# One-time weight setup (absolute sums, ternary quantisation, folded constants) spread across the prologue pieces on ScalarE, VectorE and TensorE, with the setup waits moved later

A Trainium2 kernel in raw Bass, reviewed for correctness before it was run.

## The reference

~~~python
import numpy as np
import jax
import jax.numpy as jnp
def _softmax(x, axis=-1):
    return jax.nn.softmax(x, axis=axis)
def _gelu(x):
    return jax.nn.gelu(x, approximate=True)
def _silu(x):
    return jax.nn.silu(x)
def _sigmoid(x):
    return jax.nn.sigmoid(x)
def _layernorm(x, axis=-1, eps=1e-05):
    m = jnp.mean(x, axis=axis, keepdims=True)
    v = jnp.var(x, axis=axis, keepdims=True)
    return (x - m) / jnp.sqrt(v + eps)
def _scatter_add(tgt, idx, src, axis=0):
    return tgt.at[idx].add(src)
def _segment_sum(src, seg, n):
    return jax.ops.segment_sum(src, seg, n)
kernel_name = 'mk_prb_d1_jaxref_r4_ee1492'
def setup_inputs(seed: int=0):
    np.random.seed(seed)
    _w = jnp.asarray
    def _L0_attn_setup():
        import jax, jax.numpy as jnp
        import numpy as np
        D_MODEL = 256
        NUM_HEADS = 16
        HEAD_DIM = D_MODEL // NUM_HEADS
        LN_EPS = 1e-05
        def _layernorm(x, gamma, beta):
            mu = jnp.mean(x, axis=-1, keepdims=True)
            var = jnp.mean(jnp.square(x - mu), axis=-1, keepdims=True)
            return (x - mu) * jax.lax.rsqrt(var + LN_EPS) * gamma + beta
        key = jax.random.key(seed)
        ks = jax.random.split(key, 7)
        B, S, D = (2, 512, D_MODEL)
        x = jax.random.normal(ks[0], (B, S, D), dtype=jnp.float32)
        lim1 = 1.0 / np.sqrt(D)
        W1 = jax.random.uniform(ks[1], (D, 4 * D), minval=-lim1, maxval=lim1, dtype=jnp.float32)
        b1 = jax.random.uniform(ks[2], (4 * D,), minval=-lim1, maxval=lim1, dtype=jnp.float32)
        W2 = jax.random.uniform(ks[3], (D, D), minval=-lim1, maxval=lim1, dtype=jnp.float32)
        b2 = jax.random.uniform(ks[4], (D,), minval=-lim1, maxval=lim1, dtype=jnp.float32)
        gamma = jnp.ones((D,), dtype=jnp.float32)
        beta = jnp.zeros((D,), dtype=jnp.float32)
        return {'x': x, 'W1': W1, 'b1': b1, 'W2': W2, 'b2': b2, 'gamma': gamma, 'beta': beta}
    _L0_attn_in = _L0_attn_setup()
    def _L0_ffn_setup():
        import jax, jax.numpy as jnp
        import numpy as np
        LN_EPS = 1e-05
        def layer_norm(x, g, b):
            mu = jnp.mean(x, axis=-1, keepdims=True)
            var = jnp.mean(jnp.square(x - mu), axis=-1, keepdims=True)
            return (x - mu) * jax.lax.rsqrt(var + LN_EPS) * g + b
        def ternary_quant(w):
            scale = 1.0 / jnp.clip(jnp.mean(jnp.abs(w)), 1e-05)
            wq = jnp.clip(jnp.round(w * scale), -1.0, 1.0) / scale
            return w + jax.lax.stop_gradient(wq - w)
        key = jax.random.key(seed)
        ks = jax.random.split(key, 3)
        dim, hidden = (256, 1024)
        B, S = (8, 256)
        x = jax.random.normal(ks[0], (B, S, dim), dtype=jnp.float32)
        w1 = jax.random.normal(ks[1], (hidden, dim), dtype=jnp.float32) * 0.02
        w2 = jax.random.normal(ks[2], (dim, hidden), dtype=jnp.float32) * 0.02
        return {'x': x, 'ln1_g': jnp.ones((dim,), jnp.float32), 'ln1_b': jnp.zeros((dim,), jnp.float32), 'w1': w1, 'b1': jnp.zeros((hidden,), jnp.float32), 'ln2_g': jnp.ones((hidden,), jnp.float32), 'ln2_b': jnp.zeros((hidden,), jnp.float32), 'w2': w2, 'b2': jnp.zeros((dim,), jnp.float32)}
    _L0_ffn_in = _L0_ffn_setup()
    _d = {'L0_attn_x': _L0_attn_in['x'], 'L0_attn_W1': _L0_attn_in['W1'], 'L0_attn_b1': _L0_attn_in['b1'], 'L0_attn_W2': _L0_attn_in['W2'], 'L0_attn_b2': _L0_attn_in['b2'], 'L0_attn_gamma': _L0_attn_in['gamma'], 'L0_attn_beta': _L0_attn_in['beta'], 'L0_ffn_ln1_g': _L0_ffn_in['ln1_g'], 'L0_ffn_ln1_b': _L0_ffn_in['ln1_b'], 'L0_ffn_w1': _L0_ffn_in['w1'], 'L0_ffn_b1': _L0_ffn_in['b1'], 'L0_ffn_ln2_g': _L0_ffn_in['ln2_g'], 'L0_ffn_ln2_b': _L0_ffn_in['ln2_b'], 'L0_ffn_w2': _L0_ffn_in['w2'], 'L0_ffn_b2': _L0_ffn_in['b2']}
    _x0 = _d['L0_attn_x']
    _d['L0_attn_x'] = jax.random.normal(jax.random.fold_in(jax.random.key(seed), 1), (8, 1024, 256), dtype=_x0.dtype)
    del _x0
    return _d
def reference(L0_attn_x, L0_attn_W1, L0_attn_b1, L0_attn_W2, L0_attn_b2, L0_attn_gamma, L0_attn_beta, L0_ffn_ln1_g, L0_ffn_ln1_b, L0_ffn_w1, L0_ffn_b1, L0_ffn_ln2_g, L0_ffn_ln2_b, L0_ffn_w2, L0_ffn_b2):
    def _L0_attn_ref(x, W1, b1, W2, b2, gamma, beta):
        import jax, jax.numpy as jnp
        import numpy as np
        D_MODEL = 256
        NUM_HEADS = 16
        HEAD_DIM = D_MODEL // NUM_HEADS
        LN_EPS = 1e-05
        def _layernorm(x, gamma, beta):
            mu = jnp.mean(x, axis=-1, keepdims=True)
            var = jnp.mean(jnp.square(x - mu), axis=-1, keepdims=True)
            return (x - mu) * jax.lax.rsqrt(var + LN_EPS) * gamma + beta
        B, S, D = x.shape
        H, Dh = (NUM_HEADS, HEAD_DIM)
        x_proj = jax.nn.silu(x @ W1 + b1)
        u, v, q, k = jnp.split(x_proj, 4, axis=-1)
        qh = q.reshape(B, S, H, Dh)
        kh = k.reshape(B, S, H, Dh)
        vh = v.reshape(B, S, H, Dh)
        scores = jnp.einsum('bqhd,bkhd->bhqk', qh, kh)
        attn = jax.nn.silu(scores) / S
        av = jnp.einsum('bhqk,bkhd->bqhd', attn, vh).reshape(B, S, D)
        y = _layernorm(av * u, gamma, beta) @ W2 + b2
        return y
    def _L0_ffn_ref(x, ln1_g, ln1_b, w1, b1, ln2_g, ln2_b, w2, b2):
        import jax, jax.numpy as jnp
        import numpy as np
        LN_EPS = 1e-05
        def layer_norm(x, g, b):
            mu = jnp.mean(x, axis=-1, keepdims=True)
            var = jnp.mean(jnp.square(x - mu), axis=-1, keepdims=True)
            return (x - mu) * jax.lax.rsqrt(var + LN_EPS) * g + b
        def ternary_quant(w):
            scale = 1.0 / jnp.clip(jnp.mean(jnp.abs(w)), 1e-05)
            wq = jnp.clip(jnp.round(w * scale), -1.0, 1.0) / scale
            return w + jax.lax.stop_gradient(wq - w)
        h = layer_norm(x, ln1_g, ln1_b)
        h = jnp.einsum('bsd,hd->bsh', h, ternary_quant(w1)) + b1
        h = jax.nn.gelu(h, approximate=False)
        h = layer_norm(h, ln2_g, ln2_b)
        out = jnp.einsum('bsh,dh->bsd', h, ternary_quant(w2)) + b2
        return out
    x = L0_attn_x
    xn = _layernorm(x, axis=-1)
    x = x + _L0_attn_ref(xn, L0_attn_W1, L0_attn_b1, L0_attn_W2, L0_attn_b2, L0_attn_gamma, L0_attn_beta) + _L0_ffn_ref(xn, L0_ffn_ln1_g, L0_ffn_ln1_b, L0_ffn_w1, L0_ffn_b1, L0_ffn_ln2_g, L0_ffn_ln2_b, L0_ffn_w2, L0_ffn_b2)
    return x
_drawn_inputs = setup_inputs
def setup_inputs(seed=0):
    import zlib
    import numpy as np
    out = dict(_drawn_inputs(seed))
    spreads = {'L0_attn_gamma': (1.0, 0.2),
     'L0_attn_beta': (0.0, 0.1),
     'L0_ffn_ln1_g': (1.0, 0.2),
     'L0_ffn_ln1_b': (0.0, 0.1),
     'L0_ffn_b1': (0.0, 0.1),
     'L0_ffn_ln2_g': (1.0, 0.2),
     'L0_ffn_ln2_b': (0.0, 0.1),
     'L0_ffn_b2': (0.0, 0.1)}
    factors = {}
    for name, (base, spread) in spreads.items():
        noise = np.random.default_rng([zlib.crc32(name.encode()), seed]).standard_normal(out[name].shape)
        drawn = base * np.exp(spread * noise) if base else spread * noise
        out[name] = jnp.asarray(drawn.astype(out[name].dtype))
    for name, factor in factors.items():
        out[name] = (out[name] * factor).astype(out[name].dtype)
    return out
~~~

## The kernel before

This version passed the check below.

~~~python
import numpy as np
import concourse.bass as bass
from concourse import mybir
from contextlib import ExitStack
F32 = mybir.dt.float32
F32R = mybir.dt.float32r
BF16 = mybir.dt.bfloat16
ALU = mybir.AluOpType
ACT = mybir.ActivationFunctionType
P = 128
NB, SEQ, D = 8, 1024, 256
HEADS, DH = 16, 16
HID = 1024
EPS = 1e-5
DC = D // P
HC = HID // P
T = SEQ // P
HPC = P // DH
HALF = 512
NH = SEQ // HALF
PAIR = 2 * P
NP = T // 2
PARTS = 3
QROWS = PARTS * DH
KROWS = (PARTS + 2) * DH
GROUPS = DC * NH * 2 * T
PHASE = GROUPS // DC
RUN = 2 * T
ROUND = 1.5 * 2.0 ** 23
SLOTS = {g: [] for g in range(GROUPS)}
def put(slot, kind, *args):
    SLOTS[slot].append((kind, *args))
put(0, "zt", 0), put(0, "zt", 1), put(1, "a", 0), put(2, "zt", 2), put(2, "zt", 3)
put(3, "vs", 1), put(3, "a", 1), put(4, "a", 2), put(5, "a", 3)
put(6, "k", 1, 0), put(7, "q", 1, 0), put(7, "u", 0, 0), put(8, "k", 1, 1), put(8, "u", 0, 1), put(9, "q", 1, 1)
put(10, "u", 1, 0), put(11, "u", 1, 1)
put(9, "hn", 0), put(10, "h", 0), put(11, "hn", 1), put(11, "px")
for _n in range(4):
    put(12 + _n // 2, "f1", _n // 2, _n % 2)
put(14, "h", 1)
GELU = [15, 24, 33, 42]
for _i, s in enumerate(GELU):
    put(s, "gelu", _i)
    if _i < NP - 1:
        for _n in range(4):
            put(s + _n // 2, "f1", 2 * _i + 2 + _n // 2, _n % 2)
    put(s + 1, "ln2", _i), put(s + 3, "nrm2", _i)
    if _i < NP - 2:
        put(s + 6, "hn", _i + 2), put(s + 7, "h", _i + 2)
    if _i != NP - 2:
        put(s + 4, "g", 2 * _i, 0), put(s + 5, "g", 2 * _i, 1), put(s + 7, "f2", 2 * _i)
        put(s + 7, "g", 2 * _i + 1, 0), put(s + 8, "g", 2 * _i + 1, 1), put(s + 9, "f2", 2 * _i + 1)
    else:
        put(s + 5, "g", 2 * _i, 0), put(s + 6, "g", 2 * _i, 1), put(s + 8, "f2", 2 * _i)
        put(s + 9, "g", 2 * _i + 1, 0), put(s + 9, "g", 2 * _i + 1, 1), put(s + 10, "f2", 2 * _i + 1)
put(40, "ln1"), put(50, "xn", 0)
for _i in range(NP):
    if _i < NP - 1:
        put(51 + _i, "xn", _i + 1)
    put(51 + _i, "xt", _i)
put(53, "k", 0, 0), put(54, "q", 0, 0), put(55, "k", 0, 1), put(56, "q", 0, 1)
for _i, s in enumerate((58, 59, 61, 62)):
    put(s, "v", _i)
put(63, "vs", 0)
POST = ("zt", "a")
def is_next(s):
    return s[0] in ("ln1", "xn", "xt", "v") or s[0] in ("k", "q") and s[1] == 0
FILLERS = ("zt", "a", "u", "h", "f1", "g", "f2", "xt", "k", "q", "v")
ORDER = [s for g in range(GROUPS) for s in SLOTS[g]]
PIECES = [s for s in ORDER if s[0] in FILLERS]
POS = {s: n for n, s in enumerate(PIECES)}
NPOST = sum(s[0] in POST for s in PIECES)
NNEXT = sum(is_next(s) for s in PIECES)
NPIECES = len(PIECES)
assert NPIECES % 2 == 0 and NPOST % 2 == 0 and NNEXT % 2 == 0
assert all(POS[s] < NPOST for s in PIECES if s[0] in POST)
assert all(POS[s] >= NPIECES - NNEXT for s in PIECES if is_next(s))
def bank_of(step):
    return POS[step] % 2
def turn_of(body, step):
    n = POS[step] // 2 + 1
    if isinstance(body, int) and body < 0:
        return n - (NPIECES - NNEXT) // 2
    base = body * (NPIECES // 2) + (NNEXT - NPOST) // 2
    if isinstance(body, int) and body == NB:
        base = base - NNEXT // 2
    return base + n
def hybrid_block_kernel(nc, x, W1, b1, b1c, W2, b2, gamc, betc, l1gc, l1bc, w1T, fb1, l2gc, l2bc, w2T, fb2, out):
    xv = x.rearrange("b (p t) d -> b p t d", p=P)
    ov = out.rearrange("b (p t) d -> b p t d", p=P)
    kd = [nc.dram_tensor(f"k_scratch{c}", [HPC, KROWS, SEQ], BF16, kind="Internal").ap() for c in range(DC)]
    qd = [nc.dram_tensor(f"q_scratch{c}", [HPC, QROWS, SEQ], BF16, kind="Internal").ap() for c in range(DC)]
    ctx = ExitStack()
    with ctx:
        top = [nc.sbuf_base + (-nc.sbuf_base) % 64]
        def at(name, shape, dt, offset):
            return nc.alloc_sbuf_tensor_at(name, shape, dt, offset=offset)
        def sb(name, shape, dt):
            offset = top[0]
            size = int(np.prod(shape[1:])) * (2 if dt == BF16 else 4)
            top[0] = offset + size + (-size) % 32
            return at(name, shape, dt, offset)
        QS = sb("QS", [P, HEADS, SEQ], BF16)
        KS = sb("KS", [P, HEADS, SEQ], BF16)
        V = sb("V", [P, T, HEADS // 2, 3 * DH], F32)
        uz_at = top[0]
        uz = sb("uz", [P, DC, SEQ], F32)
        attn_at = top[0]
        attn = sb("attn", [P, 2, 4, HALF], F32)
        W1h = sb("W1h", [P, DC, 4 * D], F32R)
        W1l = sb("W1l", [P, DC, 4 * D], F32R)
        Wq1 = sb("Wq1", [P, DC, HID], F32R)
        Wq2 = sb("Wq2", [P, HC, D], F32R)
        W2c = sb("W2c", [P, DC, D], F32)
        vraw = sb("vraw", [P, T, D], F32)
        xh_at = top[0]
        xh = sb("xh", [P, DC, SEQ], F32R)
        xl = sb("xl", [P, DC, SEQ], F32R)
        hid = at("hid", [P, 4, HID], F32, xh_at)
        hT_at = top[0]
        hTh = sb("hTh", [P, DC, PAIR], F32R)
        hTl = sb("hTl", [P, DC, PAIR], F32R)
        hgh = sb("hgh", [P, 2, HALF], F32R)
        hgl = sb("hgl", [P, 2, HALF], F32R)
        part_at = top[0]
        part = sb("part", [P, T, D], F32)
        xin = sb("xin", [P, T, D], F32)
        fb1b = sb("fb1b", [P, HID], F32)
        kst = sb("kst", [P, PARTS, HALF], BF16)
        qst = sb("qst", [P, PARTS, HALF], BF16)
        qkf = sb("qkf", [P, HALF], F32)
        normed = sb("normed", [P, 2, D], F32)
        tmp = sb("tmp", [P, HALF], F32)
        bvb = sb("bvb", [P, D], F32)
        cst = sb("cst", [P, D], F32)
        ident = sb("ident", [P, P], F32)
        b1s = sb("b1s", [P, 4 * DC], F32)
        gam = sb("gam", [P, DC], F32)
        bet = sb("bet", [P, DC], F32)
        l1g = sb("l1g", [P, DC], F32)
        l1b = sb("l1b", [P, DC], F32)
        l2g = sb("l2g", [P, HC], F32)
        l2b = sb("l2b", [P, HC], F32)
        epst = sb("epst", [P, 2 * T], F32)
        mhalf = sb("mhalf", [P, 2 * T], F32)
        st1 = sb("st1", [P, T, 6], F32)
        mv1 = sb("mv1", [P, T, 2], F32)
        rp1 = sb("rp1", [P, 2 * T], F32)
        rs1 = sb("rs1", [P, 2 * T], F32)
        st2 = sb("st2", [P, 2, 2, 6], F32)
        mv2 = sb("mv2", [P, 2, 2], F32)
        rp2 = sb("rp2", [P, 2], F32)
        rs2 = sb("rs2", [P, 2], F32)
        st3 = sb("st3", [P, 2, 6], F32)
        mv3 = sb("mv3", [P, T, 2], F32)
        rp3 = sb("rp3", [P, 2], F32)
        rs3 = sb("rs3", [P, T], F32)
        asum = sb("asum", [P, 2], F32)
        cm = sb("cm", [P, 2], F32)
        scl = sb("scl", [P, 2], F32)
        cq = sb("cq", [P, 2], F32)
        w1raw = at("w1raw", [P, DC, 4 * D], F32, attn_at)
        wfraw = at("wfraw", [P, DC, HID], F32, attn_at + 4 * DC * 4 * D)
        wsraw = at("wsraw", [P, HC, D], F32, hT_at)
        w2raw = at("w2raw", [P, DC * D], F32, hT_at + 4 * HC * D)
        b2b = at("b2b", [P, D], F32, hT_at + 4 * (HC + DC) * D)
        fb2b = at("fb2b", [P, D], F32, hT_at + 4 * (HC + DC + 1) * D)
        bcasts = at("bcasts", [P, DC + HC, P], F32, uz_at)
        ones = at("ones", [P, P], F32, uz_at + 4 * (DC + HC) * P)
        onesm = at("onesm", [P, P], F32, uz_at + 4 * (DC + HC + 1) * P)
        junk = at("junk", [P, HC * D], F32, part_at)
        w2g = tmp
        SP = ctx.enter_context(nc.psum_tensor("scores", [P, 4, HALF], F32))
        OP = ctx.enter_context(nc.psum_tensor("outs", [P, 2, HALF], F32))
        FP = ctx.enter_context(nc.psum_tensor("fill", [P, 2, HALF], F32))
        def sem(name):
            return ctx.enter_context(nc.semaphore(name))
        s_w1 = sem("w1_loaded")
        s_w1s = sem("w1_split")
        s_b1 = sem("projection_biases_loaded")
        s_wf = sem("wf_loaded")
        s_ws = sem("ws_loaded")
        s_vec = sem("vectors_loaded")
        s_abs = sem("abs_summed")
        s_tot = sem("abs_total")
        s_ident = sem("identity_made")
        s_const = sem("pool_constants")
        s_ones = sem("ones_made")
        s_bc = sem("setup_operands")
        s_cmm = sem("setup_products")
        s_setup = sem("setup_done")
        s_x = sem("x_loaded")
        s_norm = sem("normed_pair")
        s_mv1, s_rs1 = sem("input_moments"), sem("input_rstd")
        s_mv2, s_rs2 = sem("hidden_moments"), sem("hidden_rstd")
        s_mv3, s_rs3 = sem("z_moments"), sem("z_rstd")
        s_fill = [sem("filled0"), sem("filled1")]
        s_evac = [sem("evacuated0"), sem("evacuated1")]
        s_xh = sem("x_high_part")
        s_split = sem("qk_split")
        s_kw = sem("k_parts_written")
        s_qw = sem("q_parts_written")
        s_stack = [sem("stacked0"), sem("stacked1")]
        s_v = sem("v_ready")
        s_score = sem("scores_ready")
        s_silu = sem("attn_ready")
        s_av = sem("av_done")
        s_z = sem("z_ready")
        s_ht = sem("h_split")
        s_gelu = sem("gelu_done")
        s_hn = sem("hidden_normed")
        s_hg = sem("hidden_split")
        s_out = sem("out_written")
        block = ctx.enter_context(nc.Block())
        def wait_filled(eng, b, step):
            eng.wait_ge(s_fill[bank_of(step)], turn_of(b, step))
        def wait_evacuated(eng, b, step):
            eng.wait_ge(s_evac[bank_of(step)], turn_of(b, step))
        def steps(g, first, last):
            for s in SLOTS[g]:
                if first and s[0] in POST or last and (is_next(s) or s == ("vs", 0)):
                    continue
                yield s
        PRO = [s for s in ORDER if is_next(s) or s == ("vs", 0)]
        EPI = [s for s in ORDER if s[0] in POST]
        @block.sync
        def _(sp):
            def load_x(b):
                sp.dma_start(xin[:, :, :], xv[b, :, :, :]).then_inc(s_x, 16)
            def write_parts(b, c):
                if c == 0:
                    sp.wait_ge(s_stack[0], 96 * b)
                    sp.wait_ge(s_stack[1], 96 * b)
                for h in range(NH):
                    cols = slice(h * HALF, (h + 1) * HALF)
                    n = 2 * (NH * c + h)
                    sp.wait_ge(s_split, 8 * b + n + 1)
                    for r in range(PARTS + 2):
                        sp.dma_start(kd[c][:, r * DH:(r + 1) * DH, cols], kst[:, r % PARTS, :]).then_inc(s_kw, 16)
                    sp.wait_ge(s_split, 8 * b + n + 2)
                    for r in range(PARTS):
                        sp.dma_start(qd[c][:, r * DH:(r + 1) * DH, cols], qst[:, r, :]).then_inc(s_qw, 16)
            def load_stack(b, c, reused):
                sp.wait_ge(s_kw, 320 * b + 160 * (c + 1))
                sp.wait_ge(s_qw, 192 * b + 96 * (c + 1))
                if reused:
                    sp.wait_ge(s_score, 2 * GROUPS * (b - 1) + 2 * PHASE * (c + 1))
                heads = slice(c * HPC, (c + 1) * HPC)
                for i, first in enumerate((1, 2, 0)):
                    rows = QROWS if i < 2 else P - 2 * QROWS
                    dst = slice(i * QROWS, i * QROWS + rows)
                    sp.dma_start(KS[dst, heads, :],
                                 kd[c][:, first * DH:first * DH + rows, :].rearrange("h r n -> r h n")).then_inc(s_stack[c], 16)
                    sp.dma_start(QS[dst, heads, :],
                                 qd[c][:, 0:rows, :].rearrange("h r n -> r h n")).then_inc(s_stack[c], 16)
            def store(b):
                for i in range(2):
                    wait_evacuated(sp, b + 1, ("a", 2 * i + 1))
                    ts = slice(i * T // 2, (i + 1) * T // 2)
                    sp.dma_start(ov[b, :, ts, :], part[:, ts, :]).then_inc(s_out, 16)
            def body(b, first=False, last=False):
                if not first:
                    store(b - 1)
                write_parts(b, 1)
                load_stack(b, 1, not first)
                if not last:
                    sp.wait_ge(s_norm, NP + 2 * NP * b + NP)
                    load_x(b + 1)
                    write_parts(b + 1, 0)
                    load_stack(b + 1, 0, True)
            load_x(0)
            sp.dma_start(w1raw[:, :, :], W1.rearrange("(c p) n -> p c n", p=P)).then_inc(s_w1, 16)
            sp.dma_start(b1s[:, :], b1c).then_inc(s_b1, 16)
            sp.dma_start(bvb[:, :], b1[D:2 * D].partition_broadcast(P)).then_inc(s_b1, 16)
            sp.dma_start(wfraw[:, :, :], w1T.rearrange("(c p) n -> p c n", p=P)).then_inc(s_wf, 16)
            sp.dma_start(wsraw[:, :, :], w2T.rearrange("(c p) n -> p c n", p=P)).then_inc(s_ws, 16)
            sp.dma_start(w2raw[:, :].rearrange("p (c n) -> p c n", c=DC), W2.rearrange("(c p) n -> p c n", p=P)).then_inc(s_vec, 16)
            for dst, src in ((gam, gamc), (bet, betc), (l1g, l1gc), (l1b, l1bc), (l2g, l2gc), (l2b, l2bc)):
                sp.dma_start(dst[:, :], src).then_inc(s_vec, 16)
            for dst, src in ((fb1b, fb1), (b2b, b2), (fb2b, fb2)):
                sp.dma_start(dst[:, :], src.partition_broadcast(P)).then_inc(s_vec, 16)
            write_parts(0, 0)
            load_stack(0, 0, False)
            body(0, first=True)
            with sp.Fori(1, NB - 1) as b:
                body(b)
            body(NB - 1, last=True)
            store(NB - 1)
            sp.wait_ge(s_out, 32 * NB)
        @block.gpsimd
        def _(pool):
            nc.gpsimd.memset(ident[:, :], 0.0)
            nc.gpsimd.memset(epst[:, :], EPS).then_inc(s_const, 1)
            nc.gpsimd.memset(mhalf[:, :], -0.5).then_inc(s_const, 1)
            pool.drain()
            nc.gpsimd.affine_select(out=ident[:, :], in_=ident[:, :], compare_op=ALU.not_equal, fill=1.0,
                                    base=0, pattern=[[-1, P]], channel_multiplier=1).then_inc(s_ident, 1)
            def rsqrt(out_ap, in_ap, tmp_ap, n, done):
                nc.gpsimd.tensor_tensor(tmp_ap, in_ap, epst[:, 0:n], ALU.add)
                pool.drain()
                nc.gpsimd.tensor_tensor(out_ap, tmp_ap, mhalf[:, 0:n], ALU.pow).then_inc(done, 1)
            def input_rstd(b):
                pool.wait_ge(s_mv1, b + 1)
                nc.gpsimd.tensor_tensor(rp1[:, 0:T], mv1[:, :, 1], epst[:, 0:T], ALU.add)
                pool.drain()
                nc.gpsimd.tensor_tensor(rp1[:, T:2 * T], rp1[:, 0:T], epst[:, 0:T], ALU.mult)
                pool.drain()
                nc.gpsimd.tensor_tensor(rp1[:, T:2 * T], rp1[:, T:2 * T], mv1[:, :, 1], ALU.add)
                pool.drain()
                nc.gpsimd.tensor_tensor(rs1[:, :], rp1[:, :], mhalf[:, :], ALU.pow).then_inc(s_rs1, 1)
            def step(b, kind, *a):
                if kind in ("zt", "ln2", "ln1"):
                    pool.drain()
                if kind == "zt":
                    pool.wait_ge(s_mv3, NP * (b - 1) + a[0] + 1)
                    rsqrt(rs3[:, 2 * a[0]:2 * a[0] + 2], mv3[:, 2 * a[0]:2 * a[0] + 2, 1], rp3[:, :], 2, s_rs3)
                elif kind == "ln2":
                    pool.wait_ge(s_mv2, NP * b + a[0] + 1)
                    rsqrt(rs2[:, :], mv2[:, :, 1], rp2[:, :], 2, s_rs2)
                elif kind == "ln1":
                    input_rstd(b + 1)
            def body(b, first=False, last=False):
                for g in range(GROUPS):
                    for s in steps(g, first, last):
                        step(b, *s)
            pool.wait_ge(s_const, 2)
            step(-1, "ln1")
            nc.gpsimd.memset(V[:, :, :, :], 0.0).then_inc(s_const, 1)
            body(0, first=True)
            with pool.Fori(1, NB - 1) as b:
                body(b)
            body(NB - 1, last=True)
            for s in EPI:
                step(NB, *s)
        @block.scalar
        def _(act):
            def silu_group(b, g, first):
                for hf in range(2):
                    act.wait_ge(s_score, 2 * GROUPS * b + 2 * g + hf + 1)
                    if hf == 0 and not (first and g < 2):
                        act.wait_ge(s_av, GROUPS * b + g - 1)
                    nc.scalar.activation(attn[:, g % 2, 2 * hf:2 * hf + 2, :], SP[:, 2 * hf:2 * hf + 2, :],
                                         ACT.Silu).then_inc(s_silu, 1)
            def project(b, step, out_ap, col):
                wait_filled(act, b, step)
                k = bank_of(step)
                nc.scalar.activation(out_ap, FP[:, k, :], ACT.Silu, bias=b1s[:, col:col + 1]).then_inc(s_evac[k], 1)
            def place_v(b, c, reused):
                wait_evacuated(act, b - 1, ("v", NP - 1))
                if reused:
                    act.wait_ge(s_av, GROUPS * (b - 1) + PHASE * (c + 1))
                pairs = slice(c * HPC // 2, (c + 1) * HPC // 2)
                src = vraw[:, :, c * P:(c + 1) * P].rearrange("p t (j o d) -> p t j o d", o=2, d=DH)
                for o in range(2):
                    ins = nc.scalar.activation(V[:, :, pairs, 2 * o * DH:2 * o * DH + DH], src[:, :, :, o, :], ACT.Silu)
                ins.then_inc(s_v, 1)
            def step(b, first, kind, *a):
                me = (kind, *a)
                if kind == "xt":
                    wait_filled(act, b, me)
                    k, i = bank_of(me), a[0]
                    nc.scalar.activation(xh[:, :, i * PAIR:(i + 1) * PAIR],
                                         FP[:, k, :].rearrange("p (c n) -> p c n", c=DC), ACT.Copy).then_inc(s_xh, 1)
                elif kind in ("k", "q"):
                    c, h = a
                    n = 2 * (NH * c + h) + (kind == "q")
                    act.wait_ge(s_split, 8 * (b + 1 - c) + n)
                    project(b, me, qkf[:, :], (3 if kind == "k" else 2) * DC + c)
                elif kind == "u":
                    c, h = a
                    project(b, me, uz[:, c, h * HALF:(h + 1) * HALF], c)
                elif kind == "vs":
                    place_v(b if a[0] else b + 1, a[0], not (first and a[0] == 1))
                elif kind == "gelu":
                    i = a[0]
                    wait_evacuated(act, b, ("f1", 2 * i + 1, 1))
                    rows = hid[:, 2 * i % 4:2 * i % 4 + 2, :]
                    nc.scalar.activation(rows, rows, ACT.Gelu).then_inc(s_gelu, 1)
            def body(b, first=False, last=False):
                for g in range(GROUPS):
                    silu_group(b, g, first)
                    for s in steps(g, first, last):
                        step(b, first, *s)
            nc.scalar.preload_act_table(ACT.Silu)
            act.wait_ge(s_b1, 32)
            for s in PRO:
                if s[0] == "vs":
                    act.wait_ge(s_const, 3)
                    place_v(0, 0, False)
                else:
                    step(-1, True, *s)
            for i, (w, s) in enumerate(((wfraw, s_wf), (wsraw, s_ws))):
                act.wait_ge(s, 16)
                if i:
                    act.wait_ge(s_abs, i)
                nc.scalar.activation(junk[:, :], w[:, :, :].rearrange("p c n -> p (c n)"), ACT.Abs,
                                     accum_out=asum[:, i:i + 1]).then_inc(s_abs, 1)
            act.wait_ge(s_setup, 1)
            body(0, first=True)
            with act.Fori(1, NB - 1) as b:
                body(b)
            body(NB - 1, last=True)
        @block.vector
        def _(dve):
            V_ = nc.vector
            def split_w1():
                dve.wait_ge(s_w1, 16)
                V_.tensor_copy(W1h[:, :, :], w1raw[:, :, :])
                dve.drain()
                V_.tensor_tensor(W1l[:, :, :], w1raw[:, :, :], W1h[:, :, :].bitcast(F32), ALU.subtract).then_inc(s_w1s, 1)
            def setup():
                dve.drain()
                V_.memset(ones[:, :], 1.0).then_inc(s_ones, 1)
                V_.memset(onesm[:, :], 1.0 / D)
                dve.wait_ge(s_vec, 16 * 10)
                for c in range(DC):
                    cols = slice(c * D, (c + 1) * D)
                    V_.tensor_scalar(w2g[:, cols], w2raw[:, cols], gam[:, c:c + 1], None, ALU.mult)
                dve.wait_ge(s_ones, 1)
                for n in range(DC + HC):
                    v = bet[:, n:n + 1] if n < DC else l2b[:, n - DC:n - DC + 1]
                    ins = V_.tensor_scalar(bcasts[:, n, :], ones[:, :], v, None, ALU.mult)
                ins.then_inc(s_bc, 1)
                dve.wait_ge(s_tot, 1)
                V_.tensor_scalar(cm[:, :], OP[:, 0, D:D + 2], 1.0 / (D * HID), 1e-5, ALU.mult, ALU.max)
                dve.drain()
                V_.reciprocal(scl[:, :], cm[:, :])
                dve.drain()
                V_.reciprocal(cq[:, :], scl[:, :])
                for i, (raw, q) in enumerate(((wfraw, Wq1), (wsraw, Wq2))):
                    V_.tensor_scalar(raw[:, :, :], raw[:, :, :], scl[:, i:i + 1], 1.0, ALU.mult, ALU.min)
                    dve.drain()
                    V_.tensor_scalar(raw[:, :, :], raw[:, :, :], -1.0, ROUND, ALU.max, ALU.add)
                    dve.drain()
                    ins = V_.tensor_scalar(q[:, :, :], raw[:, :, :], ROUND, None, ALU.subtract)
                    ins.then_inc(s_bc, 1)
                dve.wait_ge(s_cmm, 1)
                for c in range(DC):
                    V_.tensor_tensor(W2c[:, c, :], w2g[:, c * D:(c + 1) * D], OP[:, 0, 0:D], ALU.subtract)
                V_.tensor_tensor(cst[:, :], OP[:, 1, 0:D], b2b[:, :], ALU.add)
                V_.scalar_tensor_tensor(out=junk[:, 0:D], in0=OP[:, 1, D:2 * D], scalar=cq[:, 1:2], in1=fb2b[:, :],
                                        op0=ALU.mult, op1=ALU.add)
                dve.drain()
                V_.tensor_tensor(cst[:, :], cst[:, :], junk[:, 0:D], ALU.add).then_inc(s_setup, 1)
            def stats(rows, st, mv, done):
                for j, views in enumerate(rows):
                    for n, v in enumerate(views):
                        V_.bn_stats(st[:, j, n, :] if len(views) > 1 else st[:, j, :], v)
                dve.drain()
                for j, views in enumerate(rows):
                    src = st[:, j, :, :].rearrange("p a b -> p (a b)") if len(views) > 1 else st[:, j, :]
                    ins = V_.bn_aggr(mv[:, j, :], src)
                ins.then_inc(done, 1)
            def norm_pair(b, i, col, after):
                if after is not None:
                    wait_filled(dve, *after)
                for j in range(2):
                    t = 2 * i + j
                    ins = V_.tensor_scalar(normed[:, j, :], xin[:, t, :], mv1[:, t, 0:1], rs1[:, col + t:col + t + 1],
                                           ALU.subtract, ALU.mult)
                ins.then_inc(s_norm, 1)
            def output(b, o):
                c, h = o // NH, o % NH
                dve.wait_ge(s_av, GROUPS * b + RUN * (o + 1))
                wait_evacuated(dve, b, ("u", c, h))
                z = uz[:, c, h * HALF:(h + 1) * HALF]
                V_.scalar_tensor_tensor(out=z, in0=OP[:, o % 2, :], scalar=1.0 / SEQ, in1=z,
                                        op0=ALU.mult, op1=ALU.mult).then_inc(s_z, 1)
            def step(b, kind, *a):
                dve.drain()
                me = (kind, *a)
                k = bank_of(me) if me in POS else None
                if kind == "zt":
                    i = a[0]
                    wait_filled(dve, b, me)
                    for j in range(2):
                        ins = V_.bn_stats(st3[:, j, :], FP[:, k, j * D:(j + 1) * D])
                    ins.then_inc(s_evac[k], 1)
                    dve.drain()
                    for j in range(2):
                        ins = V_.bn_aggr(mv3[:, 2 * i + j, :], st3[:, j, :])
                    ins.then_inc(s_mv3, 1)
                elif kind == "a":
                    i = a[0]
                    wait_filled(dve, b, me)
                    dve.wait_ge(s_rs3, NP * (b - 1) + i + 1)
                    for j in range(2):
                        t = 2 * i + j
                        ins = V_.scalar_tensor_tensor(out=part[:, t, :], in0=FP[:, k, j * D:(j + 1) * D],
                                                      scalar=rs3[:, t:t + 1], in1=part[:, t, :],
                                                      op0=ALU.mult, op1=ALU.add)
                    ins.then_inc(s_evac[k], 1)
                elif kind == "px":
                    dve.wait_ge(s_out, 32 * b)
                    V_.tensor_tensor(part[:, :, :], xin[:, :, :],
                                     cst[:, :].unsqueeze(1).broadcast_to([P, T, D]), ALU.add)
                elif kind == "hn":
                    i = a[0]
                    norm_pair(b, i, T, (b - 1, ("xt", NP - 1)) if i == 0 else (b, ("h", i - 1)))
                elif kind == "h":
                    wait_filled(dve, b, me)
                    y = tmp[:, :].rearrange("p (c n) -> p c n", c=DC)
                    for c in range(DC):
                        ins = V_.tensor_scalar(y[:, c, :], FP[:, k, c * PAIR:(c + 1) * PAIR],
                                               l1g[:, c:c + 1], l1b[:, c:c + 1], ALU.mult, ALU.add)
                    ins.then_inc(s_evac[k], 1)
                    dve.drain()
                    V_.tensor_copy(hTh[:, :, :], y)
                    dve.drain()
                    V_.tensor_tensor(hTl[:, :, :], y, hTh[:, :, :].bitcast(F32), ALU.subtract).then_inc(s_ht, 1)
                elif kind == "f1":
                    t, hf = a
                    wait_filled(dve, b, me)
                    cols = slice(hf * HALF, (hf + 1) * HALF)
                    V_.scalar_tensor_tensor(out=hid[:, t % 4, cols], in0=FP[:, k, :], scalar=cq[:, 0:1],
                                            in1=fb1b[:, cols], op0=ALU.mult, op1=ALU.add).then_inc(s_evac[k], 1)
                elif kind == "ln2":
                    i = a[0]
                    dve.wait_ge(s_gelu, NP * b + i + 1)
                    stats([[hid[:, (2 * i + j) % 4, n * HALF:(n + 1) * HALF] for n in range(2)] for j in range(2)],
                          st2, mv2, s_mv2)
                elif kind == "nrm2":
                    i = a[0]
                    dve.wait_ge(s_rs2, NP * b + i + 1)
                    for j in range(2):
                        row = hid[:, (2 * i + j) % 4, :]
                        ins = V_.tensor_scalar(row, row, mv2[:, j, 0:1], rs2[:, j:j + 1], ALU.subtract, ALU.mult)
                    ins.then_inc(s_hn, 1)
                elif kind == "g":
                    t, r = a
                    wait_filled(dve, b, me)
                    V_.tensor_tensor(tmp[:, :].rearrange("p (c n) -> p c n", n=P),
                                     FP[:, k, :].rearrange("p (c n) -> p c n", n=P),
                                     l2g[:, 4 * r:4 * r + 4].unsqueeze(2).broadcast_to([P, 4, P]),
                                     ALU.mult).then_inc(s_evac[k], 1)
                    dve.drain()
                    V_.tensor_copy(hgh[:, r, :], tmp[:, :])
                    dve.drain()
                    V_.tensor_tensor(hgl[:, r, :], tmp[:, :], hgh[:, r, :].bitcast(F32), ALU.subtract).then_inc(s_hg, 1)
                elif kind == "f2":
                    t = a[0]
                    wait_filled(dve, b, me)
                    V_.scalar_tensor_tensor(out=part[:, t, :], in0=FP[:, k, 0:D], scalar=cq[:, 1:2],
                                            in1=part[:, t, :], op0=ALU.mult, op1=ALU.add).then_inc(s_evac[k], 1)
                elif kind == "ln1":
                    dve.wait_ge(s_x, 16 * (b + 2))
                    stats([[xin[:, t, :]] for t in range(T)], st1, mv1, s_mv1)
                elif kind == "xn":
                    i = a[0]
                    if i == 0:
                        dve.wait_ge(s_rs1, b + 2)
                    prologue = isinstance(b, int) and b < 0
                    norm_pair(b, i, 0, (b, ("xt", i - 1)) if i else None if prologue else (b, ("h", NP - 1)))
                elif kind == "xt":
                    i = a[0]
                    dve.wait_ge(s_xh, NP * (b + 1) + i + 1)
                    cols = slice(i * PAIR, (i + 1) * PAIR)
                    V_.tensor_tensor(xl[:, :, cols], FP[:, k, :].rearrange("p (c n) -> p c n", c=DC),
                                     xh[:, :, cols].bitcast(F32), ALU.subtract).then_inc(s_evac[k], 1)
                elif kind in ("k", "q"):
                    c, h = a
                    dst, wrote, each = (kst, s_kw, 80) if kind == "k" else (qst, s_qw, 48)
                    wait_evacuated(dve, b, me)
                    dve.wait_ge(wrote, each * (4 * (b + 1 - c) + NH * c + h))
                    V_.tensor_copy(dst[:, 0, :], qkf[:, :])
                    dve.drain()
                    V_.tensor_tensor(qkf[:, :], qkf[:, :], dst[:, 0, :], ALU.subtract)
                    dve.drain()
                    V_.tensor_copy(dst[:, 1, :], qkf[:, :])
                    dve.drain()
                    V_.tensor_tensor(dst[:, 2, :], qkf[:, :], dst[:, 1, :], ALU.subtract).then_inc(s_split, 1)
                elif kind == "v":
                    i = a[0]
                    wait_filled(dve, b, me)
                    if i == 0:
                        dve.wait_ge(s_v, 2 * (b + 1))
                    V_.tensor_tensor(vraw[:, 2 * i:2 * i + 2, :], FP[:, k, :].rearrange("p (t n) -> p t n", t=2),
                                     bvb[:, :].unsqueeze(1).broadcast_to([P, 2, D]), ALU.add).then_inc(s_evac[k], 1)
            def body(b, first=False, last=False):
                for g in range(GROUPS):
                    for s in steps(g, first, last):
                        step(b, *s)
                    if g == 0 and not first:
                        output(b - 1, DC * NH - 1)
                    if g and g % RUN == 0:
                        output(b, g // RUN - 1)
            step(-1, "ln1")
            split_w1()
            dve.wait_ge(s_b1, 32)
            for s in PRO:
                if s != ("ln1",):
                    step(-1, *s)
            setup()
            body(0, first=True)
            with dve.Fori(1, NB - 1) as b:
                body(b)
            body(NB - 1, last=True)
            output(NB - 1, DC * NH - 1)
            for s in EPI:
                step(NB, *s)
        @block.tensor
        def _(pe):
            mm = nc.tensor.matmul
            def where(g):
                return g // PHASE, g // RUN % NH, g // T % 2, g % T
            def scores(b, g, first):
                c, h, o, t = where(g)
                if g % PHASE == 0:
                    pe.wait_ge(s_stack[c], 96 * (b + 1))
                for j in range(4):
                    if j % 2 == 0 and not (first and g == 0):
                        pe.wait_ge(s_silu, 2 * GROUPS * b + 2 * g + j // 2 - 1)
                    head = c * HPC + 2 * j + o
                    ins = mm(SP[:, j, :], KS[:, head, t * P:(t + 1) * P], QS[:, head, h * HALF:(h + 1) * HALF],
                             start=True, stop=True)
                    if j % 2:
                        ins.then_inc(s_score, 1)
            def times_v(b, g, first):
                c, h, o, t = where(g)
                if g % PHASE == 0:
                    pe.wait_ge(s_v, 2 * b + c + 1)
                if g % RUN == 0 and not (first and g < 2 * RUN):
                    pe.wait_ge(s_z, DC * NH * b + g // RUN - 1)
                pe.wait_ge(s_silu, 2 * GROUPS * b + 2 * g + 2)
                for j in range(4):
                    ins = mm(OP[32 * j:32 * j + 32, g // RUN % 2, :], V[:, t, c * HPC // 2 + j, o * DH:o * DH + 2 * DH],
                             attn[:, g % 2, j, :], start=(o == 0 and t == 0), stop=(o == 1 and t == T - 1))
                ins.then_inc(s_av, 1)
            def weights(w, kc, col):
                return w[:, kc, col:col + P]
            def step(b, kind, *a):
                me = (kind, *a)
                if me not in POS:
                    return
                k = bank_of(me)
                bank = FP[:, k, :]
                if not (isinstance(b, int) and turn_of(b, me) <= 1):
                    pe.wait_ge(s_evac[k], turn_of(b, me) - 1)
                if kind in ("xt", "h"):
                    i = a[0]
                    pe.wait_ge(s_norm, (NP + 2 * NP * b + i + 1) if kind == "h" else (2 * NP * (b + 1) + i + 1))
                    for c in range(DC):
                        for j in range(2):
                            ins = nc.tensor.transpose(bank[:, c * PAIR + j * P:c * PAIR + (j + 1) * P],
                                                      normed[:, j, c * P:(c + 1) * P], ident[:, :])
                elif kind in ("k", "q", "u"):
                    c, h = a
                    wait_evacuated(pe, b if is_next(me) else b - 1, ("xt", 2 * h + 1))
                    col = {"u": 0, "q": 2 * D, "k": 3 * D}[kind] + c * P
                    cols = slice(h * HALF, (h + 1) * HALF)
                    passes = [(w, r, kc) for kc in range(DC) for w, r in ((W1h, xh), (W1h, xl), (W1l, xh))]
                    for n, (w, r, kc) in enumerate(passes):
                        ins = mm(bank, w[:, kc, col:col + P], r[:, kc, cols], start=n == 0, stop=n == len(passes) - 1)
                elif kind == "v":
                    i = a[0]
                    wait_evacuated(pe, b, ("xt", i))
                    passes = [(w, r, kc) for kc in range(DC) for w, r in ((W1h, xh), (W1h, xl), (W1l, xh))]
                    for j in range(2):
                        toks = slice((2 * i + j) * P, (2 * i + j + 1) * P)
                        for n, (w, r, kc) in enumerate(passes):
                            ins = mm(bank[:, j * D:(j + 1) * D], r[:, kc, toks], w[:, kc, D:2 * D],
                                     start=n == 0, stop=n == len(passes) - 1)
                elif kind == "f1":
                    t, hf = a
                    pe.wait_ge(s_ht, NP * b + t // 2 + 1)
                    passes = [(r, kc) for kc in range(DC) for r in (hTh, hTl)]
                    for n, (r, kc) in enumerate(passes):
                        ins = mm(bank, r[:, kc, t % 2 * P:(t % 2 + 1) * P], Wq1[:, kc, hf * HALF:(hf + 1) * HALF],
                                 start=n == 0, stop=n == len(passes) - 1)
                elif kind == "g":
                    t, r = a
                    pe.wait_ge(s_hn, NP * b + t // 2 + 1)
                    for n in range(4):
                        col = (4 * r + n) * P
                        ins = nc.tensor.transpose(bank[:, n * P:(n + 1) * P], hid[:, t % 4, col:col + P], ident[:, :])
                elif kind == "f2":
                    t = a[0]
                    passes = [(w, r, n) for r in range(2) for n in range(4) for w in (hgh, hgl)]
                    for i, (w, r, n) in enumerate(passes):
                        if i % 8 == 0:
                            pe.wait_ge(s_hg, 2 * T * b + 2 * t + r + 1)
                        ins = mm(bank[:, 0:D], w[:, r, n * P:(n + 1) * P], Wq2[:, 4 * r + n, :],
                                 start=i == 0, stop=i == len(passes) - 1)
                elif kind == "zt":
                    i = a[0]
                    pe.wait_ge(s_z, DC * NH * b - (i < NP // 2))
                    for j in range(2):
                        for c in range(DC):
                            toks = slice((2 * i + j) * P, (2 * i + j + 1) * P)
                            ins = nc.tensor.transpose(bank[:, j * D + c * P:j * D + (c + 1) * P], uz[:, c, toks], ident[:, :])
                elif kind == "a":
                    i = a[0]
                    for j in range(2):
                        toks = slice((2 * i + j) * P, (2 * i + j + 1) * P)
                        for c in range(DC):
                            ins = mm(bank[:, j * D:(j + 1) * D], uz[:, c, toks], W2c[:, c, :], start=c == 0, stop=c == DC - 1)
                ins.then_inc(s_fill[k], 1)
            def body(b, first=False, last=False):
                for g in range(GROUPS):
                    scores(b, g, first)
                    if g == 0 and not first:
                        times_v(b - 1, GROUPS - 1, False)
                    for s in steps(g, first, last):
                        step(b, *s)
                    if g:
                        times_v(b, g - 1, first)
            pe.wait_ge(s_ident, 1)
            for s in PRO:
                if s == ("k", 0, 0):
                    pe.wait_ge(s_w1s, 1)
                step(-1, *s)
            pe.wait_ge(s_abs, 2)
            pe.wait_ge(s_ones, 1)
            mm(OP[:, 0, D:D + 2], ones[:, :], asum[:, :], start=True, stop=True).then_inc(s_tot, 1)
            pe.wait_ge(s_bc, 3)
            for c in range(DC):
                mm(OP[:, 0, 0:D], onesm[:, :], w2g[:, c * D:(c + 1) * D], start=c == 0, stop=c == DC - 1)
            for c in range(DC):
                mm(OP[:, 1, 0:D], bcasts[:, c, :], w2raw[:, c * D:(c + 1) * D], start=c == 0, stop=c == DC - 1)
            for c in range(HC):
                ins = mm(OP[:, 1, D:2 * D], bcasts[:, DC + c, :], Wq2[:, c, :].bitcast(F32), start=c == 0, stop=c == HC - 1)
            ins.then_inc(s_cmm, 1)
            pe.wait_ge(s_setup, 1)
            body(0, first=True)
            with pe.Fori(1, NB - 1) as b:
                body(b)
            body(NB - 1, last=True)
            times_v(NB - 1, GROUPS - 1, False)
            for s in EPI:
                step(NB, *s)
def kernel(L0_attn_x, L0_attn_W1, L0_attn_b1, L0_attn_W2, L0_attn_b2, L0_attn_gamma, L0_attn_beta,
           L0_ffn_ln1_g, L0_ffn_ln1_b, L0_ffn_w1, L0_ffn_b1, L0_ffn_ln2_g, L0_ffn_ln2_b, L0_ffn_w2, L0_ffn_b2):
    import numpy as _np
    import concourse.bacc as _bacc
    from concourse import mybir as _mybir
    from concourse.bass_utils import run_bass_kernel_spmd as _run
    def columns(v):
        return _np.ascontiguousarray(_np.asarray(v).reshape(-1, P).T)
    arrays = {
        "x": _np.ascontiguousarray(L0_attn_x),
        "W1": _np.ascontiguousarray(L0_attn_W1),
        "b1": _np.ascontiguousarray(L0_attn_b1),
        "b1c": columns(L0_attn_b1),
        "W2": _np.ascontiguousarray(L0_attn_W2),
        "b2": _np.ascontiguousarray(L0_attn_b2),
        "gamc": columns(L0_attn_gamma),
        "betc": columns(L0_attn_beta),
        "l1gc": columns(L0_ffn_ln1_g),
        "l1bc": columns(L0_ffn_ln1_b),
        "w1T": _np.ascontiguousarray(_np.asarray(L0_ffn_w1).T),
        "fb1": _np.ascontiguousarray(L0_ffn_b1),
        "l2gc": columns(L0_ffn_ln2_g),
        "l2bc": columns(L0_ffn_ln2_b),
        "w2T": _np.ascontiguousarray(_np.asarray(L0_ffn_w2).T),
        "fb2": _np.ascontiguousarray(L0_ffn_b2),
    }
    nc = _bacc.Bacc("TRN2", target_bir_lowering=False, num_devices=1)
    args = [nc.dram_tensor(f"in_{n}", a.shape, _mybir.dt.from_np(a.dtype), kind="ExternalInput").ap()
            for n, a in arrays.items()]
    out = nc.dram_tensor("out_dram", (NB, SEQ, D), _mybir.dt.float32, kind="ExternalOutput").ap()
    hybrid_block_kernel(nc, *args, out)
    r = _run(nc, [{f"in_{n}": a for n, a in arrays.items()}], core_ids=[0])
    return r.results[0]["out_dram"]
~~~

## The change

The change overlaps the one-time weight preparation with the prologue of the first batch instead of running it as a block afterwards. ScalarE takes the two absolute sums right after the two `q` projections. VectorE builds the broadcast operands after `q` 0 1, the scales and the ternary `Wq1` after `v` 1 and the ternary `Wq2` after `v` 3, and TensorE totals the sums into a free scores bank before `v` 0. The waits before the first batch become narrower: ScalarE waits only until the raw weights under `attn` are consumed, and TensorE waits for the folded constants only before its first write to the output banks.

~~~diff
--- before.py
+++ after.py
@@ -380,23 +380,26 @@
                 for g in range(GROUPS):
                     silu_group(b, g, first)
                     for s in steps(g, first, last):
                         step(b, first, *s)
+            def sum_of_abs(i):
+                w, loaded = ((wfraw, s_wf), (wsraw, s_ws))[i]
+                act.wait_ge(loaded, 16)
+                if i:
+                    act.wait_ge(s_abs, i)
+                nc.scalar.activation(junk[:, :], w[:, :, :].rearrange("p c n -> p (c n)"), ACT.Abs,
+                                     accum_out=asum[:, i:i + 1]).then_inc(s_abs, 1)
             nc.scalar.preload_act_table(ACT.Silu)
             act.wait_ge(s_b1, 32)
             for s in PRO:
                 if s[0] == "vs":
                     act.wait_ge(s_const, 3)
                     place_v(0, 0, False)
                 else:
                     step(-1, True, *s)
-            for i, (w, s) in enumerate(((wfraw, s_wf), (wsraw, s_ws))):
-                act.wait_ge(s, 16)
-                if i:
-                    act.wait_ge(s_abs, i)
-                nc.scalar.activation(junk[:, :], w[:, :, :].rearrange("p c n -> p (c n)"), ACT.Abs,
-                                     accum_out=asum[:, i:i + 1]).then_inc(s_abs, 1)
-            act.wait_ge(s_setup, 1)
+                if s[0] == "q":
+                    sum_of_abs(s[2])
+            act.wait_ge(s_bc, 2)
             body(0, first=True)
             with act.Fori(1, NB - 1) as b:
                 body(b)
             body(NB - 1, last=True)
@@ -407,10 +410,9 @@
                 dve.wait_ge(s_w1, 16)
                 V_.tensor_copy(W1h[:, :, :], w1raw[:, :, :])
                 dve.drain()
                 V_.tensor_tensor(W1l[:, :, :], w1raw[:, :, :], W1h[:, :, :].bitcast(F32), ALU.subtract).then_inc(s_w1s, 1)
-            def setup():
-                dve.drain()
+            def setup_broadcasts():
                 V_.memset(ones[:, :], 1.0).then_inc(s_ones, 1)
                 V_.memset(onesm[:, :], 1.0 / D)
                 dve.wait_ge(s_vec, 16 * 10)
                 for c in range(DC):
@@ -420,21 +422,23 @@
                 for n in range(DC + HC):
                     v = bet[:, n:n + 1] if n < DC else l2b[:, n - DC:n - DC + 1]
                     ins = V_.tensor_scalar(bcasts[:, n, :], ones[:, :], v, None, ALU.mult)
                 ins.then_inc(s_bc, 1)
+            def setup_scales():
                 dve.wait_ge(s_tot, 1)
-                V_.tensor_scalar(cm[:, :], OP[:, 0, D:D + 2], 1.0 / (D * HID), 1e-5, ALU.mult, ALU.max)
+                V_.tensor_scalar(cm[:, :], SP[:, 0, 0:2], 1.0 / (D * HID), 1e-5, ALU.mult, ALU.max)
                 dve.drain()
                 V_.reciprocal(scl[:, :], cm[:, :])
                 dve.drain()
                 V_.reciprocal(cq[:, :], scl[:, :])
-                for i, (raw, q) in enumerate(((wfraw, Wq1), (wsraw, Wq2))):
-                    V_.tensor_scalar(raw[:, :, :], raw[:, :, :], scl[:, i:i + 1], 1.0, ALU.mult, ALU.min)
-                    dve.drain()
-                    V_.tensor_scalar(raw[:, :, :], raw[:, :, :], -1.0, ROUND, ALU.max, ALU.add)
-                    dve.drain()
-                    ins = V_.tensor_scalar(q[:, :, :], raw[:, :, :], ROUND, None, ALU.subtract)
-                    ins.then_inc(s_bc, 1)
+            def setup_ternary(raw, q, scale):
+                dve.drain()
+                V_.tensor_scalar(raw[:, :, :], raw[:, :, :], scale, 1.0, ALU.mult, ALU.min)
+                dve.drain()
+                V_.tensor_scalar(raw[:, :, :], raw[:, :, :], -1.0, ROUND, ALU.max, ALU.add)
+                dve.drain()
+                V_.tensor_scalar(q[:, :, :], raw[:, :, :], ROUND, None, ALU.subtract).then_inc(s_bc, 1)
+            def setup_constants():
                 dve.wait_ge(s_cmm, 1)
                 for c in range(DC):
                     V_.tensor_tensor(W2c[:, c, :], w2g[:, c * D:(c + 1) * D], OP[:, 0, 0:D], ALU.subtract)
                 V_.tensor_tensor(cst[:, :], OP[:, 1, 0:D], b2b[:, :], ALU.add)
@@ -589,9 +593,16 @@
             dve.wait_ge(s_b1, 32)
             for s in PRO:
                 if s != ("ln1",):
                     step(-1, *s)
-            setup()
+                if s == ("q", 0, 1):
+                    setup_broadcasts()
+                elif s == ("v", 1):
+                    setup_scales()
+                    setup_ternary(wfraw, Wq1, scl[:, 0:1])
+                elif s == ("v", NP - 1):
+                    setup_ternary(wsraw, Wq2, scl[:, 1:2])
+            setup_constants()
             body(0, first=True)
             with dve.Fori(1, NB - 1) as b:
                 body(b)
             body(NB - 1, last=True)
@@ -616,8 +627,10 @@
                     if j % 2:
                         ins.then_inc(s_score, 1)
             def times_v(b, g, first):
                 c, h, o, t = where(g)
+                if first and g == 0:
+                    pe.wait_ge(s_setup, 1)
                 if g % PHASE == 0:
                     pe.wait_ge(s_v, 2 * b + c + 1)
                 if g % RUN == 0 and not (first and g < 2 * RUN):
                     pe.wait_ge(s_z, DC * NH * b + g // RUN - 1)
@@ -707,21 +720,22 @@
             pe.wait_ge(s_ident, 1)
             for s in PRO:
                 if s == ("k", 0, 0):
                     pe.wait_ge(s_w1s, 1)
+                if s == ("v", 0):
+                    pe.wait_ge(s_abs, 2)
+                    pe.wait_ge(s_ones, 1)
+                    mm(SP[:, 0, 0:2], ones[:, :], asum[:, :], start=True, stop=True).then_inc(s_tot, 1)
                 step(-1, *s)
-            pe.wait_ge(s_abs, 2)
-            pe.wait_ge(s_ones, 1)
-            mm(OP[:, 0, D:D + 2], ones[:, :], asum[:, :], start=True, stop=True).then_inc(s_tot, 1)
-            pe.wait_ge(s_bc, 3)
+            pe.wait_ge(s_bc, 1)
             for c in range(DC):
                 mm(OP[:, 0, 0:D], onesm[:, :], w2g[:, c * D:(c + 1) * D], start=c == 0, stop=c == DC - 1)
             for c in range(DC):
                 mm(OP[:, 1, 0:D], bcasts[:, c, :], w2raw[:, c * D:(c + 1) * D], start=c == 0, stop=c == DC - 1)
+            pe.wait_ge(s_bc, 3)
             for c in range(HC):
                 ins = mm(OP[:, 1, D:2 * D], bcasts[:, DC + c, :], Wq2[:, c, :].bitcast(F32), start=c == 0, stop=c == HC - 1)
             ins.then_inc(s_cmm, 1)
-            pe.wait_ge(s_setup, 1)
             body(0, first=True)
             with pe.Fori(1, NB - 1) as b:
                 body(b)
             body(NB - 1, last=True)
~~~

## The check

The check is the build for the chip, then a run in the instruction-level simulator with its race detector on. The run must end, and the outputs must be finite and agree with the reference within bounds. The ways it can end:

A. it passes
B. a data race: two accesses to the same memory (SBUF, PSUM or DRAM) that nothing orders, a PSUM bank conflict among them
C. a semaphore race: a wait that different increments can meet, or an increment or clear that is not ordered with a wait and can change what the wait sees
D. deadlock or hang: instructions wait on each other for ever, whether the build finds the cycle, the simulator stops, or the run times out
E. NaN or inf turns up in an output or on the way
F. wrong values: finite, but they differ from the reference by more than the check allows
G. a read of memory that was never written or still holds another tile's data, or an access out of bounds
H. the build refuses the kernel: no space, an operand or instruction that the hardware rules do not allow, or a check of the builder such as low-precision accumulation
I. the chip stops the program with an error

## The review, before the run

The prologue order `PRO` works out to ln1, xn0, xn1, xt0, xn2, xt1, xn3, xt2, k00, xt3, q00, k01, q01, v0, v1, v2, v3, vs0. ScalarE, VectorE and TensorE walk this list, so the new work can be placed in it.

**Progress.**
- ScalarE runs `sum_of_abs(0)` after q00 and `sum_of_abs(1)` after q01. They need only `s_wf` and `s_ws`, whose DMAs the sync queue issues before its first wait.
- TensorE waits `s_abs` 2 and `s_ones` 1 before v0. `s_ones` comes from VectorE after q01, which needs ScalarE's q01, which needs a TensorE q01 already issued. There is no cycle.
- VectorE waits `s_tot` after v1, and that matmul was issued before v0. TensorE's v2 and v3 need only the evacuations of v0 and v1.
- After v3, TensorE waits `s_bc` 1 and then 3. VectorE reaches 3 after v3 with no further TensorE input.
- `s_cmm` then frees `setup_constants`, and its `s_setup` frees `times_v(0, 0)`. That call happens at g = 1, so scores 0 and 1 run ahead without needing it.

**`s_bc` counts.** Only VectorE increments it: broadcasts 1, `Wq1` 2, `Wq2` 3. Waits of 1, 2 and 3 each name one point in one engine's order.

**`attn` over `w1raw` and `wfraw` (least trusted place).** `attn[:, 0]` covers the 8192 bytes of `w1raw`, and `attn[:, 1]` covers `wfraw`. ScalarE now starts on `act.wait_ge(s_bc, 2)` instead of `s_setup`. The second increment sits on the last instruction reading `wfraw`, and `split_w1` precedes it on VectorE. Both halves are free.

**`uz` over `bcasts`, `ones`, `onesm`.** ScalarE no longer waits for the constant matmuls directly. Its first `uz` write is `u` 0 0 in slot 7, behind `wait_filled`. TensorE issues that fill after the setup matmuls, and PE matmuls finish in program order (the Trainium skill, "TensorE: Matmul & The Clock Gate"). VectorE's use of this region ends at `s_bc` 1.

**Scores bank 0.** The total goes to `SP[:, 0, 0:2]`, and VectorE reads it in `setup_scales`. The next writer is `scores(0, 0)`, after TensorE's `pe.wait_ge(s_bc, 3)`, which follows that read on VectorE. It uses `start=True`, so leftover columns and bits do not matter.

**Output banks.** TensorE writes `OP` while VectorE touches only `SP` and `FP`. VectorE reads `OP` after `s_cmm`. The next write is in `times_v`, behind `if first and g == 0: pe.wait_ge(s_setup, 1)`. Loop trips pass `first=False`, so they add no wait.

**Other aliases.**
- `w2g` is `tmp`, which no prologue piece uses. The first `h` follows `s_cmm` on VectorE.
- `wsraw`, `w2raw`, `b2b` and `fb2b` lie under `hTh` to `hgl`, which VectorE writes only in the body.
- `junk` lies under `part`. The two ScalarE writes are separated by `s_abs`, and VectorE's write comes after `s_tot`.
- In-place quantisation of `wfraw` and `wsraw` follows ScalarE's reads through `s_abs`, `s_tot`.

**VectorE hazards.** `setup_ternary` begins with a drain, so `scl` and `cq` are settled. Each in-place pass has a drain between its stages. `setup_broadcasts` lost its leading drain, but it reads nothing the previous piece wrote and writes nothing that piece read or wrote, and `ones` is read behind `s_ones`. Every `step` drains first.

**Indices and numerics.** `s[2]` of `("q", 0, h)` is 0 then 1, matching the two sums. `scl[:, 0:1]` goes with `wfraw` and `scl[:, 1:2]` with `wsraw`. The arithmetic is unchanged. Interleaving Abs with Silu can at most cost table loads.

**`W2c`, `cst`.** TensorE reads `W2c` from the second batch on, long after its `s_setup` wait. `cst` stays on VectorE behind drains.

Chances: A 91%, B 4%, C 1%, D 1%, E 0.5%, F 1%, G 0.5%, H 0.5%, I 0.5%.

Forecast: A

## The result

The version passed the check.

## An earlier try

An earlier version of this change failed with a data race:

~~~text
PsumBankConflict: PSUM bank conflict (core 0): PE WRITE(outs) and the earlier DVE READ(outs) both use PSUM bank 4, partitions 0-31, and nothing orders them: the earlier instruction is DVE instruction #63 and engine PE is only synchronized with DVE instructions through #62. Two engines may not access one 2048-byte PSUM bank within the same 32-partition quadrant at the same time, reads included and whether or not their bytes overlap (here partitions 0-127 on DVE and 0-127 on PE): the bank is one single-ported RAM per partition and the hardware does not arbitrate. On trn2 the NEFF runs to completion and NRT reports TRAINIUM_NC_ERROR_TYPE_PSUM_COLLISION (NRT_EXEC_COMPLETED_WITH_ERR, code 1004), a colliding read can return corrupted data and a colliding Activation or DVE write is mostly dropped; measured for every pairing of a PE write, an Activation read or write and a DVE read or write in one block, clean across quadrants and across banks. Order the two with a semaphore wait, or put them on different banks. (neuron-cc's scheduler fences such pairs, in a pass concourse does not run; Tile serializes the accesses to each PSUM bank.)
[cut]
~~~

From that version to this one:

~~~diff
--- before.py
+++ after.py
@@ -425,7 +425,7 @@
                 ins.then_inc(s_bc, 1)
             def setup_scales():
                 dve.wait_ge(s_tot, 1)
-                V_.tensor_scalar(cm[:, :], OP[:, 0, D:D + 2], 1.0 / (D * HID), 1e-5, ALU.mult, ALU.max)
+                V_.tensor_scalar(cm[:, :], SP[:, 0, 0:2], 1.0 / (D * HID), 1e-5, ALU.mult, ALU.max)
                 dve.drain()
                 V_.reciprocal(scl[:, :], cm[:, :])
                 dve.drain()
@@ -724,7 +724,7 @@
                 if s == ("v", 0):
                     pe.wait_ge(s_abs, 2)
                     pe.wait_ge(s_ones, 1)
-                    mm(OP[:, 0, D:D + 2], ones[:, :], asum[:, :], start=True, stop=True).then_inc(s_tot, 1)
+                    mm(SP[:, 0, 0:2], ones[:, :], asum[:, :], start=True, stop=True).then_inc(s_tot, 1)
                 step(-1, *s)
             pe.wait_ge(s_bc, 1)
             for c in range(DC):
~~~

## Which parts matter

Each of these was run through the same check:

- the change without its part at lines 620 to 715 (from `if g % PHASE == 0:`) of the kernel before: read memory that it had not written, or went out of bounds ("RuntimeError: Attempt to read data for psum tensor scores (id: 1) accessed memory that's uninitialized")

## Why

The change passes because each wait it weakens is replaced by an order that still covers every access behind the old wait. The riskiest place is the PSUM bank that holds the total of the absolute sums.

**The total.** TensorE writes it with `mm(SP[:, 0, 0:2], ones[:, :], asum[:, :], start=True, stop=True).then_inc(s_tot, 1)`. VectorE reads it in `setup_scales` after `dve.wait_ge(s_tot, 1)`. The next writer of that bank is `scores(0, 0)`. It comes after `pe.wait_ge(s_bc, 3)`, and VectorE makes the third `s_bc` increment after the read.

The earlier try shows the slip that breaks this. It kept the total in `OP[:, 0, D:D + 2]`. The kernel before could do so, because its `pe.wait_ge(s_bc, 3)` stood ahead of every setup product and so covered the read.

The change starts the products on `pe.wait_ge(s_bc, 1)`, which VectorE raises in `setup_broadcasts`, before `setup_scales`. The first product writes `OP[:, 0, 0:D]`, in the same bank. The detector reported a TensorE write against an unordered VectorE read of `outs` in bank 4, synchronised only through VectorE instruction #62, with the read at #63.

That fits the code. TensorE's last VectorE order before that product is its `v` 3 wait on the evacuation of `v` 1, and the read follows that evacuation. The columns are disjoint, but the conflict counts by bank and 32-partition quadrant. Moving the total to `SP`, and nothing else, turned the failure into a pass.

**The two ends must agree.** With the TensorE part left out, the total goes to `OP` again while VectorE reads `SP`. The run stopped on an uninitialised read of `scores`. That run shows that the producer and reader must move together. It took out the `times_v` wait, the total before `v` 0 and the weakened `s_bc` wait at once, so it does not test the new `s_setup` wait alone.

**The constants in `OP`.** VectorE reads `OP[:, 0, 0:D]` and bank 1 in `setup_constants`, after `s_cmm`. TensorE's next write to `OP` is `times_v(0, 0)`, behind `if first and g == 0:` and `pe.wait_ge(s_setup, 1)`. By reading, no other wait there covers the read: `s_v` and `s_silu` reach VectorE work only up to the `v` evacuations and the third `s_bc`. Dropping this wait should give another bank conflict or lost constants (not run). It cannot lock, because `s_cmm` is attached to a matmul issued before `body(0, first=True)`.

**Raw weights under `attn`.** `act.wait_ge(s_bc, 2)` covers the last read of `wfraw`, and `split_w1` comes earlier on VectorE. There is a second order. The first `silu_group` waits on `s_score`, and TensorE issues those scores after `pe.wait_ge(s_bc, 3)`. Lowering the ScalarE wait alone would therefore probably do no harm (not run).

**Setup operands under `uz`.** ScalarE first writes `uz` in a `u` piece, behind `wait_filled`. TensorE fills that piece after the setup products that read `bcasts`, `ones` and `onesm`.

**Progress.** TensorE waits for `s_abs` and `s_ones` before `v` 0. ScalarE and VectorE supply them after `q` 0 1, which TensorE has already issued.

The evidence does not show which of the other waits are strictly needed.

## On a chip

Nothing shown says whether the overlap saves time, and no timing of either version is given. The `Abs`, `Silu` and `Gelu` results on silicon come from fitted tables with per-function error budgets (the Trainium skill, "ScalarE: Activation LUTs"), and the output error there was not measured by this run.

## The review in hindsight

The forecast was right. The step that decided it was the paragraph "Scores bank 0", which followed the total from its write through VectorE's read to `scores(0, 0)` behind `pe.wait_ge(s_bc, 3)`. The earlier try failed at this hazard while the total was still in `OP`. "Output banks" closed the other half with the `s_setup` wait in `times_v`.

One ranking was off. The review gave "least trusted place" to `attn` over `w1raw` and `wfraw`, and argued its safety, soundly, from `act.wait_ge(s_bc, 2)`. It did not mention that the wait on `s_score` in `silu_group`, with TensorE's `pe.wait_ge(s_bc, 3)` ahead of all scores, already orders those writes. The place that deserved least trust was the PSUM total. Its old protection was the `s_bc` 3 wait that the change lowered to 1 for the first products, and the review did not say that this is why the total had to leave `OP`.

## What to carry to other kernels

When a wait is moved later or its count lowered, list every earlier access it used to cover, including reads by the other engine that the wait does not name. In PSUM, check by bank and 32-partition quadrant: disjoint columns did not save the earlier try. If a small result must outlive the weakened wait, check that the earlier accesses to its bank are finished and that the bank's next writer, and any other engine's next read of that bank, is still behind the stronger one, and move its writer and reader together.
